# Layer-1 tail and closing pass: the DRAM spill of chunk sums replaced by PSUM residence, with the row, sum and x buffers re-assigned

A Trainium2 kernel in raw Bass, reviewed for correctness before it was run.

## The reference

~~~python
import numpy as np
import jax
import jax.numpy as jnp
def _softmax(x, axis=-1):
    return jax.nn.softmax(x, axis=axis)
def _gelu(x):
    return jax.nn.gelu(x, approximate=True)
def _silu(x):
    return jax.nn.silu(x)
def _sigmoid(x):
    return jax.nn.sigmoid(x)
def _layernorm(x, axis=-1, eps=1e-05):
    m = jnp.mean(x, axis=axis, keepdims=True)
    v = jnp.var(x, axis=axis, keepdims=True)
    return (x - m) / jnp.sqrt(v + eps)
def _scatter_add(tgt, idx, src, axis=0):
    return tgt.at[idx].add(src)
def _segment_sum(src, seg, n):
    return jax.ops.segment_sum(src, seg, n)
kernel_name = 'mk_gnn_preln_d1_gnn_r32_8099e9'
def setup_inputs(seed: int=0):
    np.random.seed(seed)
    _w = jnp.asarray
    def _rec_inputs():
        import jax
        import jax.numpy as jnp
        _gk = jax.random.key(seed)
        x = -0.000202 + 1 * jax.random.normal(jax.random.fold_in(_gk, 1), (50000, 128), jnp.float32)
        src = jax.random.randint(jax.random.fold_in(_gk, 2), (50000,), 0, 50000, jnp.int32)
        dst = jnp.minimum((50000 * jax.random.uniform(jax.random.fold_in(_gk, 3), (50000,)) ** 2.0).astype(jnp.int32), 49999)
        _o = jnp.argsort(dst, stable=True)
        src = src[_o]
        dst = dst[_o]
        edge_attr_128 = -2.25437e-05 + 0.999858 * jax.random.normal(jax.random.fold_in(_gk, 11), (50000, 128), jnp.float32)
        edge_type_8 = jax.random.randint(jax.random.fold_in(_gk, 13), (50000,), 0, 8, jnp.int32)
        return (x, src, dst, edge_attr_128, edge_type_8)
    x, src, dst, edge_attr_128, edge_type_8 = _rec_inputs()
    def _L0_gnn_setup():
        import jax, jax.numpy as jnp
        import numpy as np
        N_NODES = 50000
        N_EDGES = 15625
        D = 128
        R = 8
        L = 2
        BN_EPS = 1e-05
        def _rgcn_edge_conv(h, xe, src, dst, etype, w, rt, b):
            m = jax.nn.relu(h[src] + xe)
            n = h.shape[0]
            seg = etype * n + dst
            sums = jax.ops.segment_sum(m, seg, num_segments=R * n)
            cnt = jax.ops.segment_sum(jnp.ones((m.shape[0],), m.dtype), seg, num_segments=R * n)
            mean = sums / jnp.maximum(cnt, 1.0)[:, None]
            hr = mean.reshape(R, n, -1)
            out = jnp.einsum('rnd,rdo->no', hr, w)
            out = out + h @ rt + b
            return out
        def _batch_norm(h, gamma, beta):
            mu = h.mean(axis=0)
            var = jnp.mean((h - mu) ** 2, axis=0)
            return (h - mu) * jax.lax.rsqrt(var + BN_EPS) * gamma + beta
        key = jax.random.key(seed)
        ks = jax.random.split(key, 8)
        x = jax.random.normal(ks[0], (N_NODES, D), dtype=jnp.float32)
        xe = jax.random.normal(ks[1], (N_EDGES, D), dtype=jnp.float32)
        edge_index = jax.random.randint(ks[2], (2, N_EDGES), 0, N_NODES, dtype=jnp.int64)
        edge_type = jax.random.randint(ks[3], (N_EDGES,), 0, R, dtype=jnp.int64)
        w_scale = jnp.sqrt(6.0 / (D + D))
        weight = jax.random.uniform(ks[4], (L, R, D, D), jnp.float32, -w_scale, w_scale)
        root = jax.random.uniform(ks[5], (L, D, D), jnp.float32, -w_scale, w_scale)
        bias = jnp.zeros((L, D), jnp.float32)
        bn_gamma = jnp.ones((L, D), jnp.float32)
        bn_beta = jnp.zeros((L, D), jnp.float32)
        return {'x': x, 'xe': xe, 'edge_index': edge_index, 'edge_type': edge_type, 'weight': weight, 'root': root, 'bias': bias, 'bn_gamma': bn_gamma, 'bn_beta': bn_beta}
    _L0_gnn_all = _L0_gnn_setup()
    _L0_gnn_in = {k: v for k, v in _L0_gnn_all.items() if k in ('weight', 'root', 'bias', 'bn_gamma', 'bn_beta')}
    del _L0_gnn_all
    return {'x': x, 'src': src, 'dst': dst, 'edge_attr_128': edge_attr_128, 'edge_type_8': edge_type_8, 'L0_gnn_weight': _L0_gnn_in['weight'], 'L0_gnn_root': _L0_gnn_in['root'], 'L0_gnn_bias': _L0_gnn_in['bias'], 'L0_gnn_bn_gamma': _L0_gnn_in['bn_gamma'], 'L0_gnn_bn_beta': _L0_gnn_in['bn_beta']}
def reference(x, src, dst, edge_attr_128, edge_type_8, L0_gnn_weight, L0_gnn_root, L0_gnn_bias, L0_gnn_bn_gamma, L0_gnn_bn_beta):
    import jax
    import jax.numpy as jnp
    def _L0_gnn_ref(x, xe, edge_index, edge_type, weight, root, bias, bn_gamma, bn_beta):
        import jax, jax.numpy as jnp
        import numpy as np
        N_NODES = 50000
        N_EDGES = 15625
        D = 128
        R = 8
        L = 2
        BN_EPS = 1e-05
        def _rgcn_edge_conv(h, xe, src, dst, etype, w, rt, b):
            m = jax.nn.relu(h[src] + xe)
            n = h.shape[0]
            seg = etype * n + dst
            sums = jax.ops.segment_sum(m, seg, num_segments=R * n)
            cnt = jax.ops.segment_sum(jnp.ones((m.shape[0],), m.dtype), seg, num_segments=R * n)
            mean = sums / jnp.maximum(cnt, 1.0)[:, None]
            hr = mean.reshape(R, n, -1)
            out = jnp.einsum('rnd,rdo->no', hr, w)
            out = out + h @ rt + b
            return out
        def _batch_norm(h, gamma, beta):
            mu = h.mean(axis=0)
            var = jnp.mean((h - mu) ** 2, axis=0)
            return (h - mu) * jax.lax.rsqrt(var + BN_EPS) * gamma + beta
        src, dst = (edge_index[0], edge_index[1])
        h = x
        for l in range(L):
            h = _rgcn_edge_conv(h, xe, src, dst, edge_type, weight[l], root[l], bias[l])
            h = _batch_norm(h, bn_gamma[l], bn_beta[l])
            if l != L - 1:
                h = jax.nn.relu(h)
        return h
    edge_index = jnp.stack([src, dst])
    h = jnp.maximum(_layernorm(x, axis=-1), 0.0)
    x = x + _L0_gnn_ref(h, edge_attr_128, edge_index, edge_type_8, L0_gnn_weight, L0_gnn_root, L0_gnn_bias, L0_gnn_bn_gamma, L0_gnn_bn_beta)
    return x
_drawn_inputs = setup_inputs
def setup_inputs(seed=0):
    import zlib
    import numpy as np
    out = dict(_drawn_inputs(seed))
    spreads = {'L0_gnn_bias': (0.0, 0.1), 'L0_gnn_bn_gamma': (1.0, 0.2), 'L0_gnn_bn_beta': (0.0, 0.1)}
    factors = {}
    for name, (base, spread) in spreads.items():
        noise = np.random.default_rng([zlib.crc32(name.encode()), seed]).standard_normal(out[name].shape)
        drawn = base * np.exp(spread * noise) if base else spread * noise
        out[name] = jnp.asarray(drawn.astype(out[name].dtype))
    for name, factor in factors.items():
        out[name] = (out[name] * factor).astype(out[name].dtype)
    return out
~~~

## The kernel before

This version passed the check below.

Parts that the change does not touch are left out, as marked.

~~~python
import math
import concourse.bass as bass
from concourse import mybir
from contextlib import ExitStack
P = 128
FP32 = mybir.dt.float32
I32 = mybir.dt.int32
U32 = mybir.dt.uint32
BF16 = mybir.dt.bfloat16
ALU = mybir.AluOpType
ACT = mybir.ActivationFunctionType
BN_EPS = 1e-5
LN_EPS = 1e-5
def wait(eng, sem, value):
    if value > 0:
        eng.wait_ge(sem, value)
class Chain:
    def __init__(self, eng, sem):
        self.eng, self.sem, self.count = eng, sem, 0
    def mark(self, instruction):
        instruction.then_inc(self.sem, 1)
        self.count += 1
# ... lines 23 to 27 left out
def gnn_kernel(nc, x, src, dst, edge_attr, edge_type, weight, root, bias, gamma, beta, out):
    N, D = x.shape
    E = src.shape[0]
    L, R = weight.shape[0], weight.shape[1]
    assert D == P and edge_attr.shape == (E, D) and L == 2
    CW = 8
    F = -(-N // (P * CW)) * CW
    FE = F
    NC = F // CW
    PV = N - (P - 1) * F
    CR = P * CW
    LASTP = (N - (NC - 1) * CR) // CW
    assert E == N and 0 < PV < F and N == (NC - 1) * CR + LASTP * CW and 96 < LASTP < P
    NROWS = P * (F + 2)
    PADDST = P * (F + 1)
    KEYS = (R + 1) * NROWS
    BIG = float(1 << 22)
    SPARE_ROW = P * F
    T = P - 1
    H = 4
    W4 = H * D
    NT = -(-E // T)
    NTP = -(-NT // P) * P
    NB = NTP // P
    NG = -(-NT // H)
    FULLB = NT // P
    assert NB == FULLB + 1 and T * (P * FULLB) + T < E
    REST = NT - FULLB * P
    ENDW = E - (T * (NT - 1) - 1)
    HB, XB, SM, OB = 20, 4, 3, 4
    LEAD, LAST_LEAD = (20, 9), 7
    SLOTS = 4
    AHEAD = 2
    RING = (HB, 9)
    HELD = [6 * i + 6 for i in range(8)]
    OWN_FIRST = sorted([0, 1, *range(4, 37, 2), 27, 31, 37])
    ZW = 14 * D
    ZN = F * D // ZW
    CZ = -(-((KEYS + P) // P) // ZW)
    KEPT = 38
    EARLY = [c for c in range(NC) if c not in HELD]
    NE = 2 * len(EARLY)
    ES = 7
    RI = 2 * SLOTS
    ROWS = [[c for c in range(NC) if c not in (HELD, OWN_FIRST)[l]] for l in range(2)]
    NR = [len(ROWS[l]) for l in range(2)]
    def own_half(g):
        k = (g - 6) // 2
        return k if g >= 6 and g % 2 == 0 and k < 2 * len(OWN_FIRST) else None
    assert 6 + 2 * 2 * len(OWN_FIRST) <= NG
    WITH_HALF = sorted(list(range(9, NG - 1, 2)) + list(range(22, 22 + 2 * (NE - 45), 2)))
    assert len(WITH_HALF) == NE and WITH_HALF[-1] < NG - 1
    def early_half(g):
        return WITH_HALF.index(g) if g in WITH_HALF else None
    ARENA = KEPT * CW * D
    def tiles(g):
        return [s * NG + g for s in range(H) if s * NG + g < NT]
    ORDER = [(g, t) for g in range(NG) for t in tiles(g)]
    assert sorted(t for g, t in ORDER) == list(range(NT)) and tiles(0) == [s * NG for s in range(H)]
    def sums_done(l, g):
        return l * NG + g + 1
    ctx = ExitStack()
    with ctx:
        def sb(name, shape, dt=FP32):
            return ctx.enter_context(nc.sbuf_tensor(name, shape, dt))
        def sem(name):
            return ctx.enter_context(nc.semaphore(name))
        def dram(name, shape):
            return nc.dram_tensor(name, shape, FP32, kind="Internal").ap()
        h1_tab = dram("h1_rows", [P * F, D])
        hn_tab = dram("hn_rows", [P * F, D])
        acc = [dram(f"acc_{l}", [P * F + NTP * P, D]) for l in range(L)]
        inv_tab = dram("inv_rows", [P * F + 1, 1])
        key_count = dram("key_count", [KEYS + P, 1])
        spill = dram("spill", [P, (NC - KEPT) * CW * D])
        arena = sb("arena", [P, ARENA])
        chunk_mem = sb("chunk_mem", [P, 2 * SLOTS * CW * D])
        used = {"arena": 0, "chunk": 0}
        def part(which, mem, shape, dt=FP32):
            n = math.prod(shape[1:])
            flat = mem[:, used[which]:used[which] + n]
            used[which] += n
            if dt != FP32:
                flat = flat.bitcast(dt)
# ... lines 112 to 126 left out
        vec = sb("vec", [P, 6])
        bn_col = sb("bn_col", [P, L, 2])
        bn_b = sb("bn_b", [P, 2, D])
        flag_i = sb("flag_i", [1, 1], I32)
        falls = sb("falls", [P, 1])
        goes_on = sb("goes_on", [P, NB])
        J = H - 1
# ... lines 134 to 169 left out
        MK = 3
        MKS = (MK, MK - 1)
# ... lines 172 to 195 left out
        MT = 4
# ... lines 197 to 226 left out
        def eh_at(k):
            s = k % ES
            return eh[:, s, :, :] if s < SLOTS else eh_more[:, s - SLOTS, :, :]
        bstat = sb("bstat", [P, NC * 2, 6])
        bmv = sb("bmv", [P, 2])
# ... lines 232 to 235 left out
        dev_b = sb("dev_b", [P, 1])
        kept = arena[:, 0:KEPT * CW * D].rearrange("p (k n) -> p k n", k=KEPT)
        assert used["arena"] <= ARENA and used["chunk"] <= 2 * SLOTS * CW * D, used
        def words(a):
            return arena[:, a:a + CW * D]
        ZFREE = 2 * R * D + W4 + 2 * D
        assert ZFREE + CW * D == mk_from and 11 * CW * D >= mk_from + MKS[1] * (R - 1) * W4
        assert 14 * CW * D <= mk_from + MKS[0] * (R - 1) * W4 and hb_from + RING[1] * W4 <= 31 * CW * D and R * D == CW * D
        own_place = {0: words(0), 1: words(ZFREE)}
        own_place.update({c: kept[:, k, :] for c, k in zip((6, 8, 10), (11, 12, 13))})
        own_place.update({c: ac[:, s, :, :].rearrange("p c d -> p (c d)") for s, c in enumerate((4, 12, 14, 16))})
        own_place.update({c: xc[:, s, :, :].rearrange("p c d -> p (c d)") for s, c in enumerate((18, 20, 22, 24))})
        own_place.update({c: kept[:, 31 + k, :] for k, c in enumerate((26, 28, 30, 32, 34, 36, 37))})
        own_place.update({27: spare[:, 0, :], 31: spare[:, 1, :]})
        assert sorted(own_place) == OWN_FIRST
        STOOD = {2: 1, 11: 6, 13: 10, 33: 30, 35: 34}
        def own_at(i):
            return own_place[OWN_FIRST[i]]
        XLATE = ROWS[1].index(25)
        YLATE = 19
        YI = 6
        y_from = hb_from - YI * CW * D
        assert XLATE % SLOTS == 0 and y_from >= YLATE * CW * D and hb_from >= 25 * CW * D
        HELD_SLOTS = [k for k in range(NG - HB, NG) if k % HB % 2 == 0 and k % HB + 1 < HB][:len(HELD)]
        assert len(HELD_SLOTS) == len(HELD)
        def place(l, c):
            return ROWS[l].index(c) % SLOTS
        def late(c):
            return ROWS[1].index(c) >= XLATE
        def rows_at(l, c):
            if l == 0 and c in HELD:
                k = HELD_SLOTS[HELD.index(c)] % HB
                return hb[:, k:k + 2, :, :].rearrange("p s c d -> p (s c) d")
            if l == 1 and not late(c):
                k = 2 * place(1, c)
                return hb[:, k:k + 2, :, :].rearrange("p s c d -> p (s c) d")
            return xc[:, place(l, c), :, :]
        SPILLED = NC - KEPT - 2 - 2 - SLOTS
        assert SPILLED > 0 and SPILLED + 2 <= KEPT
        def acc_at(l, c):
            if l == 1:
                if c < YLATE:
                    return words(y_from + c % YI * CW * D).rearrange("p (c d) -> p c d", d=D)
                return ac[:, (c - YLATE) % SLOTS, :, :]
            s = c % RI
            if s < SLOTS:
                return ac[:, s, :, :]
            return mk_mem[:, (s - SLOTS) * CW * D:(s - SLOTS + 1) * CW * D].rearrange("p (c d) -> p c d", d=D)
        def flat_chunk(mem, s):
            return mem[:, s, :, :].rearrange("p c d -> p (c d)")
        def sums_at(c):
            k = c - KEPT
            if k < 0:
                return kept[:, c, :]
            if k < SPILLED + 2:
                return spare[:, k % 2, :]
            if c < NC - SLOTS:
                return flat_chunk(xc, place(1, c + 2))
            return flat_chunk(ac, (c - YLATE) % SLOTS)
        def spilled(c):
            return 0 <= c - KEPT < SPILLED
        def sums_last(c):
            return kept[:, c - KEPT, :] if spilled(c) else sums_at(c)
        XS = SLOTS + 1
        def x_last(c):
            if c >= SLOTS + SPILLED:
                return sums_last(c - SLOTS).rearrange("p (c d) -> p c d", d=D)
            s = c % SLOTS
            if s < 2:
                return xc[:, place(1, NC - 2 + s), :, :]
            return ht[:, s - 2, :].rearrange("p (c d) -> p c d", d=D)
        assert SPILLED <= SLOTS
        def pb(name):
            return ctx.enter_context(nc.psum_tensor(name, [P, W4], FP32))
        ps_t = [pb("ps_t0"), pb("ps_t1")]
        ps_y = [pb("ps_y0"), pb("ps_y1")]
        ps_o = [pb("ps_o0"), pb("ps_o1")]
        ps_s = [pb("ps_s0"), pb("ps_s1")]
        ps_turn, ps_type = ps_t[0], ps_s
        def own_banks(c):
            return (ps_o, ps_y)[c % 2]
        def sum_banks(c):
            return (ps_s, ps_y, ps_o)[c % 3]
        def owns_done(c):
            return 2 * sum(1 for k in OWN_FIRST if k <= c)
        def keeps_done(c):
            return 2 * sum(1 for k in ROWS[1] if k <= c)
        pool_own = sem("pool_own")
        dve_own = sem("dve_own")
# ... lines 325 to 387 left out
        first_ready = sem("first_ready")
        ac_in = [sem(f"ac_in{s}") for s in range(RI)]
        held_added = sem("held_added")
        eh_in = [sem(f"eh_in{s}") for s in range(ES)]
        eh_out = [sem(f"eh_out{s}") for s in range(ES)]
        late_in = eh_in[:SLOTS]
        eh_ready = sem("eh_ready")
        nve_ready = sem("nve_ready")
        nsd_ready = sem("nsd_ready")
        nrs_ready = sem("nrs_ready")
        nh_ready = sem("nh_ready")
        hT_ps = sem("hT_ps")
        hT_ready = sem("hT_ready")
        own_ps = sem("own_ps")
        sum_ready = sem("sum_ready")
        rows_out = [sem(f"rows_out{s}") for s in range(RI)]
        sT_ps = sem("sT_ps")
        stat_read = sem("stat_read")
        keep_ready = sem("keep_ready")
        spill_out = [sem("spill_out0"), sem("spill_out1")]
        spill_in = [sem("spill_in0"), sem("spill_in1")]
        bn_var = sem("bn_var")
        bn_sd = sem("bn_sd")
        bn_ready = sem("bn_ready")
        bnb_ps = sem("bnb_ps")
        bnb_ready = sem("bnb_ready")
        x_in = [sem(f"x_in{s}") for s in range(XS)]
        aff_ready = sem("aff_ready")
        fT_ps = sem("fT_ps")
        f_ready = sem("f_ready")
        f_out = rows_out[:SLOTS]
        block = ctx.enter_context(nc.Block())
        def row_parts(c):
            return ((0, P),) if c < NC - 1 else ((0, 96), (96, LASTP))
        def row_dma(eng, tile, a, c, semaphore, load):
            n = row_parts(c)[-1][1]
            far = bass.AP(a.tensor, c * CR * D, [[CW * D, n], [1, CW * D]]).rearrange("p (c d) -> p c d", d=D)
            for lo, hi in row_parts(c):
                o, i = (tile[lo:hi], far[lo:hi]) if load else (far[lo:hi], tile[lo:hi])
                eng.dma_start(o, i).then_inc(semaphore, 16)
        def table_dma(eng, tile, a, c, semaphore, load):
            far = bass.AP(a.tensor, c * CR * D, [[CW * D, P], [1, CW * D]])
            near = tile.rearrange("p c d -> p (c d)")
            o, i = (near, far) if load else (far, near)
            eng.dma_start(o, i).then_inc(semaphore, 16)
        def half_rows(k):
            return EARLY[k // 2] * CR + (k % 2) * H
        def rows_of(g):
            return len(tiles(g)) if early_half(g) is None else 2 * H
        def late_chunks(c):
            return sum(1 for k in range(c) if k not in EARLY)
        def rows_count(l, c):
            before = ROWS[0] if l == 1 else ROWS[0][:ROWS[0].index(c) + 1]
            n = sum(16 if k in EARLY else 16 * len(row_parts(k)) for k in before if place(0, k) == place(l, c))
            return n if l == 0 else n + 16 * (ROWS[1].index(c) // SLOTS + 1)
        def turned_count(l, c):
            if l == 0:
                return c + 1
            return NC + sum(1 for k in ROWS[1] if k <= c)
        def slot_uses(gg, ring):
            return gg // ring + 1
        def hb_slot(gg):
            return gg % NG % RING[gg // NG]
        def got_count(gg):
            return 16 * sum(len(tiles(k % NG)) for k in range(gg + 1) if hb_slot(k) == hb_slot(gg))
        def tiles_done(gg, ring):
            return sum(len(tiles(k % NG)) for k in range(gg % ring, gg + 1, ring))
        def out_count(c):
            s = c % SLOTS
            return 16 * (len(range(s, NC, RI)) + sum(len(row_parts(k)) for k in range(s, c + 1, SLOTS)))
        def y_in(c):
            return ac_in[c % YI] if c < YLATE else late_in[(c - YLATE) % SLOTS]
        def y_count(c):
            if c >= YLATE:
                return 16 * (len(range((c - YLATE) % SLOTS, NE, ES)) + (c - YLATE) // SLOTS + 1)
            return 16 * (len(range(c % YI, NC, RI)) + c // YI + 1)
        def all_stored(eng):
            for s in range(RI):
                eng.wait_ge(rows_out[s], 16 * len(range(s, NC, RI)))
        def xb_parts(g):
            ts = tiles(g)
            w = len(ts)
            if g == 0:
                return [(1, 113, 0, 1, 0), (113, P, 0, 1, 112), (0, P, 1, w - 1, T * ts[1] - 1)]
# ... lines 472 to 474 left out
        def xb_count(gg):
            return 16 * sum(len(xb_parts(k % NG)) for k in range(gg % XB, gg + 1, XB))
        @block.sync
        def _(sp):
# ... lines 479 to 514 left out
            def half_out(k):
                sp.wait_ge(eh_ready, k + 1)
                sp.dma_start(bass.AP(hn_tab.tensor, half_rows(k) * D, [[CW * D, P], [1, H * D]]),
                             eh_at(k).rearrange("p c d -> p (c d)")).then_inc(eh_out[k % ES], 16)
            for l in range(L):
                for n in range(NG):
# ... lines 521 to 523 left out
                    if l == 0 and k is not None:
                        wait(sp, eh_out[k % ES], 16 * (k // ES))
                        sp.dma_start(eh_at(k), bass.AP(x.tensor, half_rows(k) * D, [[CW * D, P], [1, H * D]])
                                     .rearrange("p (c d) -> p c d", d=D)).then_inc(eh_in[k % ES], 16)
                    k = early_half(n - 4)
                    if l == 0 and k is not None:
# ... lines 530 to 537 left out
                    if l == 1 and n % 4 == 2 and n // 4 < len(OWN_FIRST):
                        i = n // 4
                        if i == 0:
                            all_stored(sp)
                        else:
                            sp.wait_ge(ownT_ps, 2 * (i - 1))
                        table_dma(sp, own_at(i).rearrange("p (c d) -> p c d", d=D), h1_tab, OWN_FIRST[i], own_in[i % 2], True)
                def node_rows(k):
                    c = ROWS[l][k]
                    s = place(l, c)
                    if l == 1 and k < SLOTS:
                        sp.wait_ge(tr_ps, NG + NG - RING[1] + 2 * k + 2)
                    elif l == 1 and XLATE <= k < XLATE + SLOTS:
                        sp.wait_ge(held_added, owns_done((18, 20, 22, 24)[k - XLATE]))
                    elif k >= SLOTS:
                        sp.wait_ge(hT_ps, turned_count(l, ROWS[l][k - SLOTS]))
                    table_dma(sp, rows_at(l, c), (hn_tab, h1_tab)[l], c, xc_in[s], True)
                if l == 0:
                    for g in range(NG - 4, NG):
                        if early_half(g) is not None:
                            half_out(early_half(g))
                    for s in range(ES):
                        sp.wait_ge(eh_out[s], 16 * len(range(s, NE, ES)))
                for k in range(SLOTS):
                    node_rows(k)
                sp.wait_ge(joined, 16 * (l + 1))
                for c in range(NC):
                    s = c % SLOTS
                    if c + AHEAD < NC and c + AHEAD in ROWS[l][SLOTS:] and l == 0:
                        node_rows(ROWS[l].index(c + AHEAD))
                    if l == 0:
                        wait(sp, sT_ps, c - RI + 1)
                        wait(sp, rows_out[c % RI], 16 * (c // RI))
                        table_dma(sp, acc_at(0, c), acc[0], c, ac_in[c % RI], True)
                    else:
                        if YI <= c < YLATE:
                            sp.wait_ge(sT_ps, NC + c - YI + 1)
                        elif YLATE <= c < YLATE + SLOTS:
                            sp.wait_ge(held_added, owns_done((4, 12, 14, 16)[c - YLATE]))
                        elif c >= YLATE + SLOTS:
                            sp.wait_ge(sT_ps, NC + c - SLOTS + 1)
                        table_dma(sp, acc_at(1, c), acc[1], c, y_in(c), True)
                        if c + AHEAD in ROWS[1][SLOTS:]:
                            node_rows(ROWS[1].index(c + AHEAD))
            sp.wait_ge(hT_ps, turned_count(1, NC - 1))
            for c in range(NC):
                if c == 2:
                    sp.wait_ge(own_ps, 2 * turned_count(1, NC - 1))
                if SLOTS <= c < SLOTS + SPILLED:
                    sp.wait_ge(f_out[c % SLOTS], out_count(c - SLOTS))
                elif c >= SLOTS + SPILLED:
                    sp.wait_ge(fT_ps, 2 * (c - SLOTS + 1))
                row_dma(sp, x_last(c), x, c, x_in[c % XS], True)
                k = c - SLOTS
                if 0 <= k < SPILLED:
                    sp.wait_ge(spill_out[k % 2], 16 * len(range(k % 2, SPILLED, 2)))
                    sp.wait_ge(fT_ps, 2 * (k + 1))
                    sp.dma_start(kept[:, k, :], spill[:, k * CW * D:(k + 1) * CW * D]).then_inc(spill_in[k % 2], 16)
            for s in range(SLOTS):
                last = max(k for k in range(NC) if k % SLOTS == s)
                sp.wait_ge(f_out[s], out_count(last))
        @block.gpsimd
        def _(pool):
            own = Chain(pool, pool_own)
            gp = nc.gpsimd
            own.link(gp.memset(ident[:, :], 0.0))
            gp.affine_select(out=ident[:, :], in_=ident[:, :], compare_op=ALU.not_equal, fill=1.0, base=0,
# ... lines 605 to 684 left out
        def _(dve):
# ... lines 686 to 843 left out
            def group_stats(g):
# ... lines 845 to 849 left out
                if k is not None:
                    dve.wait_ge(eh_in[k % ES], 16 * (k // ES + 1))
                    for j in range(H):
                        own.mark(v.bn_stats(st6[:, H + j, :], eh_at(k)[:, j, :]))
# ... lines 854 to 915 left out
            for l in range(L):
# ... lines 917 to 933 left out
                def row_stats(c):
                    dve.wait_ge(held_in, 16 * sum(len(row_parts(k)) for k in HELD))
                    for j in range(CW):
                        own.mark(v.bn_stats(st6[:, j, :], rows_at(0, c)[:, j, :]))
# ... lines 938 to 948 left out
                def add_own(c):
                    dve.wait_ge(ac_in[c % RI], 16 * (c // RI + 1))
                    for q in range(2):
                        rows = flat(acc_at(0, c)[:, q * H:q * H + H, :])
                        dve.wait_ge(own_ps, 2 * c + q + 1)
                        v.tensor_tensor(rows, rows, own_banks(c)[q][:, :], ALU.add).then_inc(sum_ready, 1)
                def add_held(c):
                    i = OWN_FIRST.index(c)
                    dve.wait_ge(first_ready, 2 * i + 2)
                    dve.wait_ge(sT_ps, NC + c + 1)
                    for q in range(2):
                        cols_ = slice(q * W4, (q + 1) * W4)
                        v.tensor_tensor(sums_at(c)[:, cols_], sum_banks(c)[q][:, :], own_at(i)[:, cols_], ALU.add).then_inc(held_added, 1)
                def features(c):
                    n = row_parts(c)[-1][1]
                    for q in range(2):
                        if l == 0:
                            dve.wait_ge(sT_ps, c + 1)
                            rows = ps_s[q][:, :]
                        else:
                            if c in OWN_FIRST:
                                dve.wait_ge(held_added, owns_done(c) - 1 + q)
                            else:
                                dve.wait_ge(keep_ready, keeps_done(c) - 1 + q)
                            rows = sums_at(c)[:, q * W4:(q + 1) * W4]
                        ins = v.bn_stats(bstat[:, 2 * c + q, :], rows.rearrange("p (w d) -> p w d", d=D)[:, :, 0:n])
                        ins.then_inc(stat_read, 1)
                if l == 0:
                    for c in range(-3, NC + 2):
                        if c + 2 in HELD:
                            row_scales(c + 2)
                        if c + 3 in HELD:
                            row_stats(c + 3)
                        if 0 <= c - 1 < NC:
                            add_own(c - 1)
                        if c >= 2:
                            features(c - 2)
                else:
                    for c in range(NC + 1):
                        if c in OWN_FIRST:
# ... lines 989 to 991 left out
                dve.wait_ge(params_in, 16 * 5 * L)
                dve.wait_ge(stat_read, 2 * NC * (l + 1))
                own.link(v.bn_aggr(bmv[:, :], bstat[:, :, :].rearrange("p n k -> p (n k)")))
                v.tensor_scalar(bsd[:, :], bmv[:, 1:2], BN_EPS, None, ALU.add).then_inc(bn_var, 1)
# ... lines 996 to 1006 left out
            for c in range(NC):
                dve.wait_ge(x_in[c % XS], 16 * sum(len(row_parts(k)) for k in range(c % XS, c + 1, XS)))
                for q in range(2):
                    dve.wait_ge(fT_ps, 2 * c + q + 1)
                    rows = flat(x_last(c)[:, q * H:q * H + H, :])
                    v.tensor_tensor(rows, rows, ps_t[q][:, :], ALU.add).then_inc(f_ready, 1)
        @block.scalar
        def _(act):
# ... lines 1015 to 1034 left out
            def root_of(g):
                w = rows_of(g)
                act.wait_ge(ve_ready, g + 1)
                a_.activation(sd[:, 0:w], ve[:, 0:w], ACT.Sqrt).then_inc(sd_ready, 1)
            def normalised(g):
                act.wait_ge(rs_ready, g + 1)
# ... lines 1041 to 1051 left out
            def message(g, l):
# ... lines 1053 to 1055 left out
                wait(act, y_ps, gg - MT + 1)
                a_.activation(mt[:, gg % MT, 0:n], ps_turn[:, 0:n], ACT.Relu).then_inc(m_ready, 1)
            def products_out(g, l):
                gg = l * NG + g
# ... lines 1060 to 1065 left out
            def carry(g, l):
# ... lines 1067 to 1070 left out
                if g == 0:
                    a_.activation(to, zeros[0:1, 0:w * D], ACT.Copy).then_inc(carried, 1)
                else:
                    act.wait_ge(o_ps, sums_done(l, g - 1))
                    a_.activation(to, ps_o[(gg - 1) % 2][0:1, 0:w * D], ACT.Copy).then_inc(carried, 1)
            def sums_out(g, l):
                gg = l * NG + g
# ... lines 1078 to 1083 left out
            def first_turned(k):
# ... lines 1085 to 1087 left out
                a_.activation(ht[:, k % 2, 0:W4], ps_t[1][:, :], ACT.Relu, scale=bn_col[:, 0, 0:1],
                              bias=bn_col[:, 0, 1:2]).then_inc(ownT_ready, 1)
            def first_out(k):
                act.wait_ge(first_ps, k + 1)
                a_.activation(own_at(k // 2)[:, k % 2 * W4:(k % 2 + 1) * W4], ps_t[1][:, :], ACT.Copy).then_inc(first_ready, 1)
            for l in range(L):
                for i in range(-3, NG + 2):
# ... lines 1095 to 1111 left out
                wait(act, joined, 16 * l)
                a_.activation(join_sum[:, :], ps_y[0][0:J, 0:D], ACT.Copy).then_inc(join_ready, 1)
                def own_rows(c, l=l):
                    u = turned_count(l, c) - 1
                    for q in range(2):
                        act.wait_ge(hT_ps, u + 1)
                        wait(act, own_ps, 2 * (u - 2) + q + 1)
                        part_ = ht[:, u % 2, q * W4:(q + 1) * W4]
                        if l == 0:
                            ins = a_.activation(part_, ps_t[q][:, :], ACT.Copy)
                        else:
                            ins = a_.activation(part_, ps_t[q][:, :], ACT.Relu, scale=bn_col[:, 0, 0:1], bias=bn_col[:, 0, 1:2])
                        ins.then_inc(hT_ready, 1)
                def rows_scaled(c):
                    u = late_chunks(c)
                    act.wait_ge(nrs_ready, u + 1)
                    for j in range(CW):
                        row = rows_at(0, c)[:, j, :]
                        ins = a_.activation(row, row, ACT.Relu, scale=rstd[:, u % 2, j:j + 1], bias=nmr[:, u % 2, j:j + 1])
                    ins.then_inc(nh_ready, 1)
                def store_sums(c):
                    act.wait_ge(sum_ready, 2 * c + 2)
                    table_dma(act, acc_at(0, c), h1_tab, c, rows_out[c % RI], False)
                def keep_sums(c):
                    u = turned_count(1, c) - 1
                    if c in STOOD:
                        act.wait_ge(held_added, owns_done(STOOD[c]))
                    for q in range(2):
                        act.wait_ge(own_ps, 2 * u + q + 1)
                        k = c - KEPT
                        if 2 <= k < SPILLED + 2:
                            act.wait_ge(spill_out[k % 2], 16 * (k // 2))
                            act.wait_ge(stat_read, 2 * NC + 2 * (c - 2) + q + 1)
                        a_.activation(sums_at(c)[:, q * W4:(q + 1) * W4], sum_banks(c)[q][:, :], ACT.Copy).then_inc(keep_ready, 1)
                    if spilled(c):
                        act.wait_ge(keep_ready, keeps_done(c))
                        act.dma_start(spill[:, k * CW * D:(k + 1) * CW * D], sums_at(c)).then_inc(spill_out[k % 2], 16)
                if l == 0:
                    for c in range(-3, NC + 2):
                        if 0 <= c < NC:
                            own_rows(c)
                        if 0 <= c - 2 < NC:
                            store_sums(c - 2)
                        if c + 2 in HELD:
                            rows_scaled(c + 2)
                        if c + 3 in HELD:
                            act.wait_ge(nve_ready, late_chunks(c + 3) + 1)
                            a_.activation(sd[:, :], ve[:, :], ACT.Sqrt).then_inc(nsd_ready, 1)
                else:
                    for c in range(NC + 2):
                        if c in ROWS[1]:
                            own_rows(c)
                        if c - 2 in ROWS[1]:
                            keep_sums(c - 2)
                act.wait_ge(bn_var, l + 1)
                a_.activation(bsq[:, :], bsd[:, :], ACT.Sqrt).then_inc(bn_sd, 1)
            act.wait_ge(bn_ready, 2)
            for c in range(NC + 1):
                if c < NC:
                    if spilled(c):
                        act.wait_ge(spill_in[(c - KEPT) % 2], 16 * ((c - KEPT) // 2 + 1))
                    sums = sums_last(c)
                    for q in range(2):
                        part_ = sums[:, q * W4:(q + 1) * W4]
                        a_.activation(part_, part_, ACT.Identity, scale=bn_col[:, 1, 0:1], bias=bn_col[:, 1, 1:2]).then_inc(aff_ready, 1)
                if c >= 1:
                    s = (c - 1) % SLOTS
                    act.wait_ge(f_ready, 2 * c)
                    row_dma(act, x_last(c - 1), out, c - 1, f_out[s], False)
        @block.tensor
        def _(pe):
            te = nc.tensor
            def on_all(to, col):
                return te.matmul(to, col.to_broadcast([P, P]), ident[:, :], start=True, stop=True)
            def cols(bank, of):
                for b in range(NB):
                    last = te.transpose(bank[:, b * P:(b + 1) * P], of[:, b, 0:P], ident[:, :])
                return last
            pe.wait_ge(consts, 6)
# ... lines 1191 to 1273 left out
            def first_product(k):
                pe.wait_ge(ownT_ready, k + 1)
                te.matmul(ps_t[1][:, :], root_sb[:, D:2 * D], ht[:, k % 2, 0:W4], start=True, stop=True).then_inc(first_ps, 1)
            for l in range(L):
                for i in range(-2, NG + 1):
# ... lines 1279 to 1301 left out
                def rows_turned(c, l=l):
                    if l == 0 and c not in EARLY:
                        pe.wait_ge(nh_ready, late_chunks(c) + 1)
                    else:
                        pe.wait_ge(xc_in[place(l, c)], rows_count(l, c))
                    wait(pe, hT_ready, 2 * (turned_count(l, c) - 1))
                    for j in range(CW):
                        last = te.transpose(ps_t[j // H][:, (j % H) * D:(j % H + 1) * D], rows_at(l, c)[:, j, :], ident[:, :])
                    last.then_inc(hT_ps, 1)
                def own_product(c):
                    for q in range(2):
                        pe.wait_ge(hT_ready, 2 * c + q + 1)
                        wait(pe, sum_ready, 2 * (c - 2) + q + 1)
                        for j in range(H):
                            k = (q * H + j) * D
                            last = te.matmul(own_banks(c)[q][:, j * D:(j + 1) * D], ht[:, c % 2, k:k + D], root_sb[:, 0:D],
                                             start=True, stop=True)
                        last.then_inc(own_ps, 1)
                def sums_turned(c, l=l):
                    if l == 0:
                        pe.wait_ge(sum_ready, 2 * c + 2)
                        wait(pe, stat_read, 2 * c)
                    else:
                        pe.wait_ge(y_in(c), y_count(c))
                        if c == 0:
                            pe.wait_ge(stat_read, 2 * NC)
                        elif c == 1:
                            pe.wait_ge(join_ready, 2)
                        elif c - 3 in OWN_FIRST:
                            pe.wait_ge(held_added, owns_done(c - 3))
                        elif c >= 3:
                            pe.wait_ge(keep_ready, keeps_done(c - 3))
                    to = ps_s if l == 0 else sum_banks(c)
                    alone = l == 0 or c in OWN_FIRST
                    for j in range(CW):
                        last = te.matmul(to[j // H][:, (j % H) * D:(j % H + 1) * D], acc_at(l, c)[:, j, :], ident[:, :],
                                         is_transpose=True, start=alone or j % H == 0, stop=alone)
                    last.then_inc(sT_ps, 1)
                def product_added(c):
                    u = turned_count(1, c) - 1
                    for q in range(2):
                        pe.wait_ge(hT_ready, 2 * u + q + 1)
                        for j in range(H):
                            k = (q * H + j) * D
                            last = te.matmul(sum_banks(c)[q][:, j * D:(j + 1) * D], root_sb[:, D:2 * D], ht[:, u % 2, k:k + D],
                                             start=False, stop=j == H - 1)
                        last.then_inc(own_ps, 1)
                if l == 0:
                    for c in range(NC + 2):
# ... lines 1351 to 1354 left out
                        if c >= 2:
                            sums_turned(c - 2)
                else:
                    for c in range(NC + 2):
                        if c >= 2:
                            sums_turned(c - 2)
                        if c - 2 in ROWS[1]:
                            product_added(c - 2)
                        if c in ROWS[1]:
                            rows_turned(c)
                if l == 0:
                    pe.wait_ge(bn_ready, 1)
                    for k in range(2):
                        last = on_all(ps_o[0][:, k * D:(k + 1) * D], bn_col[:, 0, k:k + 1])
                    last.then_inc(bnb_ps, 1)
                    pe.wait_ge(bnb_ready, 1)
            for c in range(NC):
                sums = sums_last(c)
                for q in range(2):
                    pe.wait_ge(aff_ready, 2 * c + q + 1)
                    wait(pe, f_ready, 2 * (c - 1) + q + 1)
                    for j in range(H):
                        a = (q * H + j) * D
                        last = te.transpose(ps_t[q][:, j * D:(j + 1) * D], sums[:, a:a + D], ident[:, :])
                    last.then_inc(fT_ps, 1)
_INS = ['x', 'src', 'dst', 'edge_attr_128', 'edge_type_8', 'L0_gnn_weight', 'L0_gnn_root', 'L0_gnn_bias',
        'L0_gnn_bn_gamma', 'L0_gnn_bn_beta']
def kernel(**inputs):
# ... lines 1383 to 1388 left out
    for name in _INS:
        a = _np.ascontiguousarray(inputs[name])
        arrays[f"in_{name}_dram"] = a
        args.append(nc.dram_tensor(f"in_{name}_dram", a.shape, _mybir.dt.from_np(a.dtype), kind="ExternalInput").ap())
    out = nc.dram_tensor("out_0_dram", inputs["x"].shape, _mybir.dt.float32, kind="ExternalOutput").ap()
# ... lines 1394 to 1397 left out
~~~

## The change

The change removes the round trip of three chunk sums through the DRAM tensor `spill`. The sums of the last three chunks (46 to 48) stay in their PSUM bank pairs. The batch-norm statistics and the closing affine step read them there. Rows and accumulators of those chunks share two `xc` and two `ac` slots, so the other slots can keep the sums of chunks 40 to 43. The first `x` tiles move to `ac` and `ht`, and those tiles are reused as the affine output for chunks 46 to 48.

~~~diff
--- before.py
+++ after.py
@@ -98,9 +98,8 @@
         hn_tab = dram("hn_rows", [P * F, D])
         acc = [dram(f"acc_{l}", [P * F + NTP * P, D]) for l in range(L)]
         inv_tab = dram("inv_rows", [P * F + 1, 1])
         key_count = dram("key_count", [KEYS + P, 1])
-        spill = dram("spill", [P, (NC - KEPT) * CW * D])
         arena = sb("arena", [P, ARENA])
         chunk_mem = sb("chunk_mem", [P, 2 * SLOTS * CW * D])
         used = {"arena": 0, "chunk": 0}
         def part(which, mem, shape, dt=FP32):
@@ -252,8 +251,11 @@
         def own_at(i):
             return own_place[OWN_FIRST[i]]
         XLATE = ROWS[1].index(25)
         YLATE = 19
+        TAIL = KEPT + 2
+        IN_BANKS = NC - 3
+        assert TAIL + 6 == IN_BANKS
         YI = 6
         y_from = hb_from - YI * CW * D
         assert XLATE % SLOTS == 0 and y_from >= YLATE * CW * D and hb_from >= 25 * CW * D
         HELD_SLOTS = [k for k in range(NG - HB, NG) if k % HB % 2 == 0 and k % HB + 1 < HB][:len(HELD)]
@@ -268,44 +270,43 @@
                 return hb[:, k:k + 2, :, :].rearrange("p s c d -> p (s c) d")
             if l == 1 and not late(c):
                 k = 2 * place(1, c)
                 return hb[:, k:k + 2, :, :].rearrange("p s c d -> p (s c) d")
+            if l == 1 and c >= TAIL + 6:
+                c = TAIL + 4 + c % 2
             return xc[:, place(l, c), :, :]
-        SPILLED = NC - KEPT - 2 - 2 - SLOTS
-        assert SPILLED > 0 and SPILLED + 2 <= KEPT
+        def y_slot(c):
+            return (c if c < TAIL + 6 else TAIL + 4 + c % 2) - YLATE
         def acc_at(l, c):
             if l == 1:
                 if c < YLATE:
                     return words(y_from + c % YI * CW * D).rearrange("p (c d) -> p c d", d=D)
-                return ac[:, (c - YLATE) % SLOTS, :, :]
+                return ac[:, y_slot(c) % SLOTS, :, :]
             s = c % RI
             if s < SLOTS:
                 return ac[:, s, :, :]
             return mk_mem[:, (s - SLOTS) * CW * D:(s - SLOTS + 1) * CW * D].rearrange("p (c d) -> p c d", d=D)
         def flat_chunk(mem, s):
             return mem[:, s, :, :].rearrange("p c d -> p (c d)")
         def sums_at(c):
-            k = c - KEPT
-            if k < 0:
+            if c < KEPT:
                 return kept[:, c, :]
-            if k < SPILLED + 2:
-                return spare[:, k % 2, :]
-            if c < NC - SLOTS:
+            if c < TAIL:
+                return spare[:, c - KEPT, :]
+            if c < TAIL + 2:
                 return flat_chunk(xc, place(1, c + 2))
-            return flat_chunk(ac, (c - YLATE) % SLOTS)
-        def spilled(c):
-            return 0 <= c - KEPT < SPILLED
-        def sums_last(c):
-            return kept[:, c - KEPT, :] if spilled(c) else sums_at(c)
+            if c < TAIL + 4:
+                return flat_chunk(ac, y_slot(c) % SLOTS)
+            return flat_chunk(xc, place(1, TAIL + 4 + (c + 3) % 2))
         XS = SLOTS + 1
         def x_last(c):
-            if c >= SLOTS + SPILLED:
-                return sums_last(c - SLOTS).rearrange("p (c d) -> p c d", d=D)
-            s = c % SLOTS
-            if s < 2:
-                return xc[:, place(1, NC - 2 + s), :, :]
-            return ht[:, s - 2, :].rearrange("p (c d) -> p c d", d=D)
-        assert SPILLED <= SLOTS
+            if c >= SLOTS:
+                return sums_at(c - SLOTS).rearrange("p (c d) -> p c d", d=D)
+            if c < 2:
+                return acc_at(1, NC - 2 + c)
+            return ht[:, c - 2, :].rearrange("p (c d) -> p c d", d=D)
+        def scaled_at(c):
+            return sums_at(c) if c < IN_BANKS else x_last(c - IN_BANKS).rearrange("p c d -> p (c d)")
         def pb(name):
             return ctx.enter_context(nc.psum_tensor(name, [P, W4], FP32))
         ps_t = [pb("ps_t0"), pb("ps_t1")]
         ps_y = [pb("ps_y0"), pb("ps_y1")]
@@ -403,10 +404,8 @@
         rows_out = [sem(f"rows_out{s}") for s in range(RI)]
         sT_ps = sem("sT_ps")
         stat_read = sem("stat_read")
         keep_ready = sem("keep_ready")
-        spill_out = [sem("spill_out0"), sem("spill_out1")]
-        spill_in = [sem("spill_in0"), sem("spill_in1")]
         bn_var = sem("bn_var")
         bn_sd = sem("bn_sd")
         bn_ready = sem("bn_ready")
         bnb_ps = sem("bnb_ps")
@@ -455,12 +454,13 @@
         def out_count(c):
             s = c % SLOTS
             return 16 * (len(range(s, NC, RI)) + sum(len(row_parts(k)) for k in range(s, c + 1, SLOTS)))
         def y_in(c):
-            return ac_in[c % YI] if c < YLATE else late_in[(c - YLATE) % SLOTS]
+            return ac_in[c % YI] if c < YLATE else late_in[y_slot(c) % SLOTS]
         def y_count(c):
             if c >= YLATE:
-                return 16 * (len(range((c - YLATE) % SLOTS, NE, ES)) + (c - YLATE) // SLOTS + 1)
+                q = y_slot(c) % SLOTS
+                return 16 * (len(range(q, NE, ES)) + sum(1 for k in range(YLATE, c + 1) if y_slot(k) % SLOTS == q))
             return 16 * (len(range(c % YI, NC, RI)) + c // YI + 1)
         def all_stored(eng):
             for s in range(RI):
                 eng.wait_ge(rows_out[s], 16 * len(range(s, NC, RI)))
@@ -548,8 +548,10 @@
                     if l == 1 and k < SLOTS:
                         sp.wait_ge(tr_ps, NG + NG - RING[1] + 2 * k + 2)
                     elif l == 1 and XLATE <= k < XLATE + SLOTS:
                         sp.wait_ge(held_added, owns_done((18, 20, 22, 24)[k - XLATE]))
+                    elif l == 1 and c >= TAIL + 6:
+                        sp.wait_ge(hT_ps, turned_count(1, c - 2))
                     elif k >= SLOTS:
                         sp.wait_ge(hT_ps, turned_count(l, ROWS[l][k - SLOTS]))
                     table_dma(sp, rows_at(l, c), (hn_tab, h1_tab)[l], c, xc_in[s], True)
                 if l == 0:
@@ -573,27 +575,24 @@
                         if YI <= c < YLATE:
                             sp.wait_ge(sT_ps, NC + c - YI + 1)
                         elif YLATE <= c < YLATE + SLOTS:
                             sp.wait_ge(held_added, owns_done((4, 12, 14, 16)[c - YLATE]))
+                        elif c >= TAIL + 6:
+                            sp.wait_ge(sT_ps, NC + c - 1)
                         elif c >= YLATE + SLOTS:
                             sp.wait_ge(sT_ps, NC + c - SLOTS + 1)
                         table_dma(sp, acc_at(1, c), acc[1], c, y_in(c), True)
-                        if c + AHEAD in ROWS[1][SLOTS:]:
-                            node_rows(ROWS[1].index(c + AHEAD))
-            sp.wait_ge(hT_ps, turned_count(1, NC - 1))
+                        for x_c in ((c + AHEAD,) if c + AHEAD < TAIL + 6 else {TAIL + 5: (c + 1, c + 2), TAIL + 6: (c + 2,)}.get(c, ())):
+                            if x_c in ROWS[1][SLOTS:]:
+                                node_rows(ROWS[1].index(x_c))
             for c in range(NC):
-                if c == 2:
+                if c < 2:
+                    sp.wait_ge(sT_ps, 2 * NC - 1 + c)
+                elif c == 2:
                     sp.wait_ge(own_ps, 2 * turned_count(1, NC - 1))
-                if SLOTS <= c < SLOTS + SPILLED:
-                    sp.wait_ge(f_out[c % SLOTS], out_count(c - SLOTS))
-                elif c >= SLOTS + SPILLED:
+                elif c >= SLOTS:
                     sp.wait_ge(fT_ps, 2 * (c - SLOTS + 1))
                 row_dma(sp, x_last(c), x, c, x_in[c % XS], True)
-                k = c - SLOTS
-                if 0 <= k < SPILLED:
-                    sp.wait_ge(spill_out[k % 2], 16 * len(range(k % 2, SPILLED, 2)))
-                    sp.wait_ge(fT_ps, 2 * (k + 1))
-                    sp.dma_start(kept[:, k, :], spill[:, k * CW * D:(k + 1) * CW * D]).then_inc(spill_in[k % 2], 16)
             for s in range(SLOTS):
                 last = max(k for k in range(NC) if k % SLOTS == s)
                 sp.wait_ge(f_out[s], out_count(last))
         @block.gpsimd
@@ -967,11 +966,13 @@
                             rows = ps_s[q][:, :]
                         else:
                             if c in OWN_FIRST:
                                 dve.wait_ge(held_added, owns_done(c) - 1 + q)
+                            elif c < IN_BANKS:
+                                dve.wait_ge(keep_ready, keeps_done(c) - 1 + q)
                             else:
-                                dve.wait_ge(keep_ready, keeps_done(c) - 1 + q)
-                            rows = sums_at(c)[:, q * W4:(q + 1) * W4]
+                                dve.wait_ge(own_ps, 2 * turned_count(1, c) - 1 + q)
+                            rows = sums_at(c)[:, q * W4:(q + 1) * W4] if c < IN_BANKS else sum_banks(c)[q][:, :]
                         ins = v.bn_stats(bstat[:, 2 * c + q, :], rows.rearrange("p (w d) -> p w d", d=D)[:, :, 0:n])
                         ins.then_inc(stat_read, 1)
                 if l == 0:
                     for c in range(-3, NC + 2):
@@ -1137,16 +1138,9 @@
                     if c in STOOD:
                         act.wait_ge(held_added, owns_done(STOOD[c]))
                     for q in range(2):
                         act.wait_ge(own_ps, 2 * u + q + 1)
-                        k = c - KEPT
-                        if 2 <= k < SPILLED + 2:
-                            act.wait_ge(spill_out[k % 2], 16 * (k // 2))
-                            act.wait_ge(stat_read, 2 * NC + 2 * (c - 2) + q + 1)
                         a_.activation(sums_at(c)[:, q * W4:(q + 1) * W4], sum_banks(c)[q][:, :], ACT.Copy).then_inc(keep_ready, 1)
-                    if spilled(c):
-                        act.wait_ge(keep_ready, keeps_done(c))
-                        act.dma_start(spill[:, k * CW * D:(k + 1) * CW * D], sums_at(c)).then_inc(spill_out[k % 2], 16)
                 if l == 0:
                     for c in range(-3, NC + 2):
                         if 0 <= c < NC:
                             own_rows(c)
@@ -1157,24 +1151,27 @@
                         if c + 3 in HELD:
                             act.wait_ge(nve_ready, late_chunks(c + 3) + 1)
                             a_.activation(sd[:, :], ve[:, :], ACT.Sqrt).then_inc(nsd_ready, 1)
                 else:
-                    for c in range(NC + 2):
+                    for c in range(NC):
                         if c in ROWS[1]:
                             own_rows(c)
-                        if c - 2 in ROWS[1]:
+                        if c - 2 in ROWS[1] and c - 2 < TAIL + 4:
                             keep_sums(c - 2)
+                        if c - 3 in (TAIL + 4, TAIL + 5):
+                            keep_sums(c - 3)
                 act.wait_ge(bn_var, l + 1)
                 a_.activation(bsq[:, :], bsd[:, :], ACT.Sqrt).then_inc(bn_sd, 1)
             act.wait_ge(bn_ready, 2)
             for c in range(NC + 1):
                 if c < NC:
-                    if spilled(c):
-                        act.wait_ge(spill_in[(c - KEPT) % 2], 16 * ((c - KEPT) // 2 + 1))
-                    sums = sums_last(c)
+                    if c >= IN_BANKS:
+                        k = c - IN_BANKS
+                        act.wait_ge(f_out[k % SLOTS], out_count(k))
                     for q in range(2):
-                        part_ = sums[:, q * W4:(q + 1) * W4]
-                        a_.activation(part_, part_, ACT.Identity, scale=bn_col[:, 1, 0:1], bias=bn_col[:, 1, 1:2]).then_inc(aff_ready, 1)
+                        part_ = scaled_at(c)[:, q * W4:(q + 1) * W4]
+                        of = part_ if c < IN_BANKS else sum_banks(c)[q][:, :]
+                        a_.activation(part_, of, ACT.Identity, scale=bn_col[:, 1, 0:1], bias=bn_col[:, 1, 1:2]).then_inc(aff_ready, 1)
                 if c >= 1:
                     s = (c - 1) % SLOTS
                     act.wait_ge(f_ready, 2 * c)
                     row_dma(act, x_last(c - 1), out, c - 1, f_out[s], False)
@@ -1368,9 +1365,9 @@
                         last = on_all(ps_o[0][:, k * D:(k + 1) * D], bn_col[:, 0, k:k + 1])
                     last.then_inc(bnb_ps, 1)
                     pe.wait_ge(bnb_ready, 1)
             for c in range(NC):
-                sums = sums_last(c)
+                sums = scaled_at(c)
                 for q in range(2):
                     pe.wait_ge(aff_ready, 2 * c + q + 1)
                     wait(pe, f_ready, 2 * (c - 1) + q + 1)
                     for j in range(H):
~~~

## The check

The check is the build for the chip, then a run in the instruction-level simulator with its race detector on. The run must end, and the outputs must be finite and agree with the reference within bounds. The ways it can end:

A. it passes
B. a data race: two accesses to the same memory (SBUF, PSUM or DRAM) that nothing orders, a PSUM bank conflict among them
C. a semaphore race: a wait that different increments can meet, or an increment or clear that is not ordered with a wait and can change what the wait sees
D. deadlock or hang: instructions wait on each other for ever, whether the build finds the cycle, the simulator stops, or the run times out
E. NaN or inf turns up in an output or on the way
F. wrong values: finite, but they differ from the reference by more than the check allows
G. a read of memory that was never written or still holds another tile's data, or an access out of bounds
H. the build refuses the kernel: no space, an operand or instruction that the hardware rules do not allow, or a check of the builder such as low-precision accumulation
I. the chip stops the program with an error

## The review, before the run

Sizes: NC = 49, KEPT = 38, TAIL = 40, IN_BANKS = 46. `ROWS[1]` has 27 chunks and contains all of 38 to 48.

**Closing-pass reuse of `x_last(0..2)` (least trusted).** ACT overwrites the tiles of stored chunks 0, 1 and 2 after `act.wait_ge(f_out[k % SLOTS], out_count(k))`.
- For k = 0 the wait is 16*(7+1) = 128. By then ACT has issued stores 0, 4, ..., 44, all on `f_out[0]`, and no wait sits between them.
- The Trainium skill's DMA page says that two DMAs in flight on one semaphore can fill each other's count. On paper, later stores could therefore meet this wait.
- The passing version already had this shape. SP issued spill reloads k = 0 and k = 2 on `spill_in[0]` from one queue, with nothing waiting between them. ACT then waited for only 16 at chunk 38.
- The check accepted that. Here too, every increment after layer 0 comes from one issuing queue, in order, and store 0 is 45 chunks old. This is a hardware weakness and the main remaining risk.

**`xc` slots.** Rows 42, 43, 44, 45, 46, 47, 48 use slots 0, 1, 2, 3, 2, 3, 2.
- Rows 46 to 48 wait for `turned_count(1, c - 2)`, which is exactly the previous user of the slot.
- `xc_in` is still indexed by the unmodified `place`, and `rows_count` matches it. Chunk 46 is the seventh layer-1 load on `xc_in[0]`.
- Sums 40 and 41 go to slots 0 and 1. PE issues `product_added(40)` before `rows_turned(42)`, so `own_ps` alone would not protect the slot. ACT runs `own_rows(42)`, which waits for `hT_ps`, before `keep_sums(40)`.
- Sums 44 and 45 go to slots 3 and 2. The `c - 3` delay puts them after `own_rows(47)` and `own_rows(48)`.

**`ac` slots.** Accumulators 42 to 48 use 3, 0, 1, 2, 1, 2, 1.
- For c >= 46, `NC + c - 1` means `sums_turned(c-2)` is complete, which is the slot's last reader.
- `y_count` adds the eighth and ninth uses of slot 1 and the eighth use of slot 2. Only one load per semaphore is in flight.
- Sums 42 and 43 overwrite their own accumulators after `own_ps`, which follows the transposes on PE.

**Early `x` loads.** `x_last(0)` is slot 2 and waits for `sT_ps` 97, which is accumulator 47 read. `x_last(1)` is slot 1 and waits for 98. `ht` waits for `own_ps` 152 = 2*(49+27), so every product is done. From chunk 4, `fT_ps` protects `sums_at(c-4)`. Load 5 reuses `x_in[0]` only after chunk 1 is transposed, which implies DVE consumed load 0.

**PSUM.** Chunks 46, 47 and 48 use `ps_y`, `ps_o` and `ps_s`.
- `sums_turned` waits for keeps 43, 44 and 45 before writing them.
- Nothing writes those banks afterwards. The closing transposes use `ps_t`, and the `ps_o[0]` broadcast is inside `if l == 0`.
- `features` waits for `2 * turned_count(1, c) - 1 + q`, the exact increment for that half. The other half is another bank.
- The accumulation group ends with `stop=j == H - 1` before the read.
- ACT's read follows `bn_ready`, hence every statistics read.

**Deadlock.** SP's tail order is y44, y45, rows46, rows47, y46, rows48, y47, y48.
- Rows46 needs `rows_turned(44)`. y46 needs `sums_turned(44)`. Rows48 needs `rows_turned(46)`. All depend on loads already issued.
- PE's `sums_turned(47)` and `sums_turned(48)` need keeps 44 and 45. ACT reaches those after `own_rows(47)` and `own_rows(48)`, which depend on earlier PE work.
- ACT stops at `range(NC)`. The last keep needed is 45, and `keep_ready` reaches that count.

**Shapes and values.** `scaled_at` returns flat [P, 1024] everywhere. Chunk 48 still uses 106 valid columns, and layer 0 already ran `bn_stats` on PSUM in this form. The partial `x` load of chunk 48 lands in initialised `sums_at(44)`. No new allocation is made.

Chances: A 73, B 8, C 12, D 2, E 1, F 2, G 1, H 1, I 0.

Forecast: A

## The result

The version failed with a semaphore race.

~~~text
SemaphoreRace: Activation (I-33144) waits for semaphore $228 rows_out0 >= 128, which can be met by Activation (I-32966) (incremented it to 128) and also by Activation (I-33142) (incremented it to 304): on hardware the wait may pass after either.
~~~

## The repair

A later version passed the same check. Against the failing version:

~~~diff
--- before.py
+++ after.py
@@ -1158,28 +1158,27 @@
                         if c - 2 in ROWS[1] and c - 2 < TAIL + 4:
                             keep_sums(c - 2)
                         if c - 3 in (TAIL + 4, TAIL + 5):
                             keep_sums(c - 3)
                 act.wait_ge(bn_var, l + 1)
                 a_.activation(bsq[:, :], bsd[:, :], ACT.Sqrt).then_inc(bn_sd, 1)
             act.wait_ge(bn_ready, 2)
             for c in range(NC + 1):
                 if c < NC:
-                    if c >= IN_BANKS:
-                        k = c - IN_BANKS
-                        act.wait_ge(f_out[k % SLOTS], out_count(k))
                     for q in range(2):
                         part_ = scaled_at(c)[:, q * W4:(q + 1) * W4]
                         of = part_ if c < IN_BANKS else sum_banks(c)[q][:, :]
                         a_.activation(part_, of, ACT.Identity, scale=bn_col[:, 1, 0:1], bias=bn_col[:, 1, 1:2]).then_inc(aff_ready, 1)
                 if c >= 1:
                     s = (c - 1) % SLOTS
                     act.wait_ge(f_ready, 2 * c)
+                    if 0 <= c - 1 - SLOTS < NC - IN_BANKS:
+                        act.wait_ge(f_out[s], out_count(c - 1 - SLOTS))
                     row_dma(act, x_last(c - 1), out, c - 1, f_out[s], False)
         @block.tensor
         def _(pe):
             te = nc.tensor
             def on_all(to, col):
                 return te.matmul(to, col.to_broadcast([P, P]), ident[:, :], start=True, stop=True)
             def cols(bank, of):
                 for b in range(NB):
                     last = te.transpose(bank[:, b * P:(b + 1) * P], of[:, b, 0:P], ident[:, :])
~~~

## Which parts matter

Each of these was run through the same check:

- only the part of the repair at lines 1167 to 1169 (from `if c >= IN_BANKS:`) of the failing version: failed with a data race ("RaceCondition: Single-core race (core 0) / WRITE(chunk_mem) without proper synchronization with prior op READ(chunk_mem) that updates rows_out0 to 128, but this WRITE only waited on rows_out0 >= 112. The prior op is SDMA packets on HWDGE queue of Activation (qActDynamicHW) engines 0,1,2,3,4,5,6,7,8,9,10,11,12,13,14,15 (#90 on engine 0). / Prior Instruction I-32966 : ACT DMACopy wait:S[f_ready]>=2 out=[dt.float32@out_0_dram_set:[[1024, 128], [1, 1024]]] in=[dt.float32@chunk_mem_set+6144:[[8192, 128], [1, 1024]]] queue=qActDynamicHW mode=Copy oob_is_err=Tr")
- only the part of the repair at lines 1177 to 1177 (from `row_dma(act, x_last(c - 1), out, c - 1, f_out[s], False)`) of the failing version: passed the check

## Why

**The fault.** It lies in the closing pass on ACT, in these added lines:

`k = c - IN_BANKS`
`act.wait_ge(f_out[k % SLOTS], out_count(k))`

From trip c = 46 on, ACT overwrites the tile `x_last(k)`, which was the source of the store of chunk k. The wait is meant to show that this store has finished. The tool prints the semaphore as `rows_out0` because `f_out = rows_out[:SLOTS]`.

**The arithmetic.** For slot 0, layer 0 leaves `16 * len(range(0, 49, 8))` = 112. `out_count(0)` adds 16 for chunk 0, giving 128.

In trip c the wait comes first and the store of chunk c-1 comes last. Store 0 is therefore issued in trip 1, after `act.wait_ge(f_ready, 2 * c)` with the value 2. The race report of the partial run prints I-32966 with `wait:S[f_ready]>=2`, so I-32966 is store 0.

When trip 46 reaches its wait, ACT has issued stores 0 to 44. Twelve of them (0, 4, ..., 44) use `f_out[0]`. They bring it to 112 + 12*16 = 304, the value the tool gives for I-33142, so I-33142 is store 44.

Between store 0 and store 44 ACT has no wait on `f_out[0]`, and SP's one in the closing pass stands after its last x load. A threshold of 128 then asks for any sixteen increments out of 192. It does not name store 0. By the same count, slot 1 at trip 47 and slot 2 at trip 48 wait for 112 with up to 288 issued; the tool stopped before reporting those.

**What the change removed.** The earlier version used the same threshold safely. SP waited `f_out[c % SLOTS], out_count(c - SLOTS)` at c = 4, 5, 6, before loading x chunk c. Store 4 needs `f_ready` for chunk 4, which needs that load. So store 4 could not be issued until store 0 had finished, and 128 had only one possible source. The change deleted those SP waits and asked the question some forty trips later.

**The repair.** It adds, before `row_dma`:

`if 0 <= c - 1 - SLOTS < NC - IN_BANKS:`
`act.wait_ge(f_out[s], out_count(c - 1 - SLOTS))`

This acts at c = 5, 6, 7, before stores 4, 5 and 6 are issued. At c = 5 only store 0 is outstanding on slot 0, so 128 can mean nothing else. ACT has then seen store 0 finish, and its own program order places the write of trip 46 later. This is a cure: when each of the three waits is reached, only one store is in flight on its slot.

The runs of parts decide the rest. With the new wait alone, and the old wait kept, the check passes. The old wait is then harmless, since its value has already been observed. With only the old wait removed, the check reports a data race: the WRITE had `only waited on rows_out0 >= 112`, the layer-0 total. So the ordering is really needed, and deleting the late wait is only tidying.

The slot remapping in `xc` and `ac`, the sums left in PSUM, the `bn_stats` reads and the early x loads are not at fault. They are unchanged in the version that passes.

**Not settled.** The earlier version issued reloads 0 and 2 on `spill_in[0]`, and the code shown has no wait on that semaphore between them. ACT waited there for 16, and the check accepted it. No text shown explains why that was not reported.

## On a chip

It could do harm: the Trainium skill's DMA page says that two DMAs in flight on one semaphore can fill each other's count, so the wait could pass while one DMA engine still has to read chunk 0's tile, and that part of the output would hold chunk 46's values. By the code, such an engine would have to be still at store 0 when ACT has issued stores 0 to 44, so in practice it may be rare. No run on a chip is shown.

## The review in hindsight

The review found the exact place, called it least trusted, worked out 128 and the later stores 0, 4, ..., 44 with no wait between them, and cited the right rule. It then gave C 12 and forecast A.

The step that went wrong is the dismissal: "The passing version already had this shape", followed by "every increment after layer 0 comes from one issuing queue, in order". The first took one accepted case, `spill_in[0]`, as a guide to how the checker judges such waits. The second treated issue order as completion order, which the page it had just cited contradicts. "This is a hardware weakness" rested on that same case for expecting that the check would not report it.

The diff held a closer precedent. The removed SP line `sp.wait_ge(f_out[c % SLOTS], out_count(c - SLOTS))` used the same semaphore and the same threshold, before the next store on that slot could be issued. Comparing the old and new positions of `f_out >= 128` shows one possible source before the change and twelve after it. That comparison needed no run and pointed to C.

Nothing shown contradicts the other sections (slots, banks, tail order, deadlock): the repaired version leaves the code they cover as it was and passes.

## What to carry to other kernels

When a change moves a DMA completion wait to a later point, count again how many DMAs on that semaphore can be issued before the wait is reached. A threshold below the total already issued does not by itself identify one transfer, even when all come from one queue in order. Check that some wait for the transfer stands before the next DMA on that semaphore is issued; program order then carries that fact to later instructions of the engine that waited, but says nothing of any other transfer that uses the buffer in between. A similar pattern that an earlier check accepted does not close the doubt.
